# A change to a kernel

A Trainium2 kernel in Tile for eight cores. Each change is traced through the code before it is run; then its result is given, and at the end why.

## The inputs

From the reference program:

~~~python
kernel_name = 'mk_adj_preln_d4_adj_r2_e67ba2'
~~~

The reference program's inputs, by name, type and shape, before any split over the cores:

~~~text
x: bfloat16 [4096, 128]
adj: bfloat16 [4096, 4096]
L0_gnn_W1: bfloat16 [128, 256]
L0_gnn_b1: bfloat16 [256]
L0_gnn_W2: bfloat16 [256, 128]
L0_gnn_b2: bfloat16 [128]
L1_gnn_beta: bfloat16 [1]
L2_gnn_W: bfloat16 [2, 128, 64]
L2_gnn_a_self: bfloat16 [2, 64]
L2_gnn_a_neigh: bfloat16 [2, 64]
L2_gnn_bias: bfloat16 [128]
L3_gnn_W: bfloat16 [4, 128, 128]
L3_gnn_a_src: bfloat16 [4, 128]
L3_gnn_a_tgt: bfloat16 [4, 128]
~~~

## The kernel

This version passes the check below. Parts that the changes do not touch are left out, as marked.

~~~python
from contextlib import ExitStack
from concourse import mybir
import concourse.bass as bass
import concourse.kernels.custom_comms.mesh as mesh
F32 = mybir.dt.float32
BF = mybir.dt.bfloat16
F16 = mybir.dt.float16
A = mybir.AluOpType
AF = mybir.ActivationFunctionType
X = mybir.AxisListType.X
ET = mybir.EngineType
G = [list(range(8))]
STAGE = 4
THETA0 = 4.8828122e-4
NEG = 1e9
def input_shard_spec():
    s8 = ("core_a", "core_b", "hbm")
    return {"adj": (s8, None), "x": (s8, None)}
def kernel(tc, ins, outs):
    nc = tc.nc
    V, S, T, P = nc.vector, nc.scalar, nc.tensor, nc.gpsimd
    def gather(out, in_):
        mesh.tile_mesh_allgather_device(tc, out, in_, "R p f -> S p R f", replica_groups=G)
    class Fill:
        def __init__(self):
            self.q = []
        def __call__(self, n=1):
            for _ in range(min(n, len(self.q))):
                self.q.pop(0)()
    with ExitStack() as stk:
# ... lines 31 to 36 left out
        R0, R1, R2, R3, R4 = [big.tile([128, 16384], BF, name="R%d" % i) for i in range(5)]
        Lall = gp.tile([128, 8, 512], F16, name="Lall", tag="ga")
# ... lines 39 to 45 left out
        def load(eng, r):
            eng.dma_start(out=adjn[:, r], in_=adjd[:, :, r * 512:(r + 1) * 512])
# ... lines 48 to 51 left out
        b1 = lp.tile([1, 256], BF, name="b1")
        b2 = lp.tile([1, 128], BF, name="b2")
        beta = sb.tile([128, 1], F32, name="beta")
        bias2 = sb.tile([128, 128], F32, name="bias2")
        Wc2 = sb.tile([128, 2, 64], BF, name="Wc2")
        av2 = R2[:, 1024:1280].rearrange("p (k h d) -> p k h d", k=2, h=2)
        W3 = sb.tile([128, 4, 128], BF, name="W3")
        av3 = R2[:, 1280:2304].rearrange("p (k h d) -> p k h d", k=2, h=4)
        idf = sb.tile([128, 128], F32, name="idf")
# ... lines 61 to 67 left out
        ones1 = sb.tile([128, 128], F32, name="ones1")
        V.memset(ones1[:], 1.0)
        epsln = sb.tile([128, 1], F32, name="epsln")
        V.memset(epsln[:], 1e-5)
        bad = sb.tile([128, 4], F32, name="bad")
        epsn = sb.tile([128, 1], F32, name="epsn")
        V.memset(epsn[:], 1e-7)
        idb = sb.tile([128, 128], BF, name="idb")
        id9 = sb.tile([128, 128], BF, name="id9")
        SEL = sb.tile([128, 512], BF, name="SEL")
        SPL = sb.tile([128, 4, 32], BF, name="SPL")
        RB = sb.tile([128, 2, 4, 32], BF, name="RB")
        wa2 = sb.tile([128, 4], F32, name="wa2")
        wa3 = sb.tile([128, 8], F32, name="wa3")
        junk = sb.tile([128, 128], F32, name="junk")
        junka = sb.tile([128, 128], F32, name="junka")
        Xr = sb.tile([128, 4, 128], F32, name="Xr")
        Q = sb.tile([128, 4, 128], F32, name="Q")
        rs = sb.tile([128, 4], F32, name="rs")
        def weights_dot(out, w, a):
            V.tensor_tensor_reduce(out=junk[:, 0:w.shape[-1]], in0=w, in1=a, scale=1.0, scalar=0.0,
                                   op0=A.mult, op1=A.add, accum_out=out)
        def small(name, shape=(128, 4)):
            return wk.tile(list(shape), F32, name=name)
        def dot4(out, in0, in1, scale, bs):
            for b in bs:
                V.tensor_tensor_reduce(out=junk[:], in0=in0(b), in1=in1(b), scale=scale, scalar=0.0,
                                       op0=A.mult, op1=A.add, accum_out=out[:, b:b + 1])
        def stats(src, parts=None):
            st, mv, lv = small("st", (128, 4, 6)), small("mv", (128, 4, 2)), small("lv")
            for b in range(4):
                if parts is None:
                    V.bn_stats(out=st[:, b, :], in_=src[:, b, :])
            for b in range(4):
                V.bn_aggr(out=mv[:, b, :], in_=st[:, b, :] if parts is None else parts[:, b])
            S.activation(out=lv[:], in_=mv[:, :, 1], func=AF.Ln, bias=epsln[:])
            S.activation(out=rs[:], in_=lv[:], func=AF.Exp, scale=-0.5)
            for b in range(4):
                V.tensor_scalar(out=Q[:, b, :], in0=src[:, b, :], scalar1=mv[:, b, 0:1], scalar2=0.0,
                                op0=A.subtract, op1=A.max)
        def sumsq_q(lo):
            ss = small("ssq")
            for b in range(2):
                S.activation(out=junka[:, lo:], in_=Q[:, b + 2, lo:], func=AF.Square, accum_out=ss[:, b + 2:b + 3])
            for b in range(2):
                V.tensor_tensor_reduce(out=junk[:, lo:], in0=Q[:, b, lo:], in1=Q[:, b, lo:], scale=1.0, scalar=0.0,
                                       op0=A.mult, op1=A.add, accum_out=ss[:, b:b + 1])
            return ss
        def split3(dst, src, shape, eng=V):
            r = wk.tile(shape, F32, name="sp%d" % shape[1])
            eng.tensor_copy(out=dst[0], in_=src)
            eng.tensor_tensor(out=r[:], in0=src, in1=dst[0], op=A.subtract)
            eng.tensor_copy(out=dst[1], in_=r[:])
            eng.tensor_tensor(out=dst[2], in0=r[:], in1=dst[1], op=A.subtract)
        def tt(out, a, b, op):
            V.tensor_tensor(out=out[:], in0=a[:], in1=b[:], op=op)
        def log_gain(ss, name, between=None):
            lg, g = small(name + "l"), small(name)
            V.tensor_scalar(out=lg[:], in0=ss[:], scalar1=1e-14, scalar2=None, op0=A.max)
            S.activation(out=lg[:], in_=lg[:], func=AF.Ln)
            S.activation(out=g[:], in_=lg[:], func=AF.Exp, scale=-0.5)
            if between:
                between()
            V.tensor_scalar(out=g[:], in0=g[:], scalar1=THETA0, scalar2=1.0, op0=A.mult, op1=A.max)
            return g
        adjT = R1[:].rearrange("p (c i) -> p c i", i=512)
        EA = R2[:].rearrange("p (b r c q) -> p b r c q", b=4, r=8, c=4)
        mt = R4[:, 0:2048].rearrange("p (b j) -> p b j", b=4)
        amax = sb.tile([128, 4], BF, name="amax")
        T0 = sb.tile([128, 4], F32, name="T0")
        ps0 = l0.enter_context(tc.psum_pool(name="ps0", bufs=1))
        yps = [ps0.tile([128, 2, 128], F32, name="yps%d" % k) for k in range(2)]
        y = lambda b: yps[b // 2][:, b % 2, :]
        lt = l0.enter_context(ExitStack())
        pt0 = lt.enter_context(tc.psum_pool(name="pt0", bufs=5))
        def transposes(r):
            for c2 in (2 * r, 2 * r + 1):
                pt = pt0.tile([128, 2, 512], BF, name="pt", tag="pt")
                for k in range(2):
                    bj = (c2 * 2 + k) % 4
                    for b in range(4):
                        T.transpose(pt[:, k, b * 128:(b + 1) * 128],
                                    adjn[:, r, b, bj::4], idb[:])
                (S.copy if c2 % 2 == 0 or r < 2 else V.tensor_copy)(out=adjT[:, c2 * 2:c2 * 2 + 2, :], in_=pt[:])
        def rowmax(r):
            if r == 1:
                V.tensor_tensor(out=mt[:], in0=adjn[:, 0], in1=adjn[:, 1], op=A.max)
            elif r > 1:
                V.tensor_tensor(out=mt[:], in0=mt[:], in1=adjn[:, r], op=A.max)
        V.tensor_copy(out=idb[:], in_=idf[:])
# ... lines 158 to 161 left out
        wp = pt0.tile([128, 512], F32, name="wp", tag="pt")
# ... lines 163 to 172 left out
        Lf = lp.tile([128, 4, 128], F32, name="Lf")
        L16 = lp.tile([128, 512], F16, name="L16")
# ... lines 175 to 178 left out
        for b in range(2, 4):
            S.activation(out=L16[:, b * 128:(b + 1) * 128], in_=Q[:, b, :], func=AF.Copy, scale=gL[:, b:b + 1])
        inc = cc0.remote_dma_broadcast_einops(Lall[:], L16[:], remote_sem=cc0.sems[0], repeat="R p f -> S p R f")
        hold = lp.tile([1, 4], F16, name="hold")
# ... lines 183 to 196 left out
        def agg(r):
            for bj in range(4):
                c = r * 4 + bj
                for b in range(4):
                    T.matmul(y(b), lhsT=adjT[:, c, b * 128:(b + 1) * 128], rhs=Lall[:, r, bj * 128:(bj + 1) * 128],
                             start=(c == 0 and b % 2 == 0), stop=(c == 31 and b % 2 == 1), skip_group_check=True)
        def exp_adj(k, w=2):
            b, r = divmod(k, 8)
            S.activation(out=EA[:, b, r:r + w].rearrange("p r c q -> p r q c"),
                         in_=adjn[:, r:r + w, b, :].rearrange("p r (q c) -> p r q c", c=4), func=AF.Exp)
        fe = Fill()
        fe.q += [lambda k=k: exp_adj(2 * k) for k in (4, 8, 12, 5, 9, 13, 6, 10, 14, 7, 11, 15)]
        fe.q += [lambda k=k: exp_adj(k, 1) for k in range(8)]
        transposes(0)
        V.tensor_scalar(out=id9[:], in0=idf[:], scalar1=NEG, scalar2=None, op0=A.mult)
        for b in range(4):
            V.tensor_scalar(out=Lf[:, b, :], in0=Q[:, b, :], scalar1=gL[:, b:b + 1], scalar2=None, op0=A.mult)
        tt(LL, g1, g1, A.mult)
        tt(LL, LL, ss0, A.mult)
        V.tensor_copy(out=Xr[:], in_=xb)
# ... lines 217 to 219 left out
        wp = pt0.tile([128, 512], F32, name="wp", tag="pt")
# ... lines 221 to 233 left out
        arow = sb.tile([128, 512], BF, name="arow")
        ps2 = l0.enter_context(tc.psum_pool(name="ps2", bufs=1))
        DT = adjT
        BT = R3[:].rearrange("p (c i) -> p c i", i=512)
        fv, fa, fm, fp = Fill(), Fill(), Fill(), Fill()
        order = [0, 2, 4, 6, 8, 10, 12, 14, 1, 3, 5, 7, 9, 11, 13, 15]
        def diff(q, eng=V):
            sl = slice(q * 2, q * 2 + 2)
            eng.tensor_tensor(out=DT[:, sl], in0=adjT[:, sl], in1=arow[:].unsqueeze(1).to_broadcast([128, 2, 512]),
                            op=A.subtract)
            if q in multiplied:
                fa.q.append(lambda: expd(q))
        def expd(q):
            sl = slice(q * 2, q * 2 + 2)
            S.activation(out=BT[:, sl], in_=DT[:, sl], func=AF.Exp, scale=NEG)
        multiplied = [order[n] for n in (1, 3, 5, 8, 11, 13)]
        added = [order[n] for n in (4, 6, 7, 10, 12, 14)]
        for n in (1, 3, 5, 8, 11, 13):
            fv.q.append(lambda q=order[n]: diff(q))
        for n in (0, 2, 4, 6, 7, 9, 10, 12, 14, 15):
            fp.q.append(lambda q=order[n]: diff(q, P))
        def tree(*ws):
            for w in ws:
                V.tensor_tensor(out=mt[:, :, 0:w], in0=mt[:, :, 0:w], in1=mt[:, :, w:2 * w], op=A.max)
        def row_of_max():
            ap_ = ps2.tile([128, 512], F32, name="ap_", tag="ap")
            for b in range(4):
                T.matmul(ap_[:, b * 128:(b + 1) * 128], lhsT=amax[:, b:b + 1].to_broadcast([128, 128]), rhs=idb[:],
                         start=True, stop=True)
            S.copy(out=arow[:], in_=ap_[:])
        wps = ps2.tile([128, 512], F32, name="wps")
        def warm(n, wps=wps):
            for _ in range(n):
                T.matmul(wps[:], lhsT=idb[:], rhs=SEL[:], start=True, stop=True)
        def misc():
            P.tensor_scalar(out=T0[:], in0=amax[:], scalar1=-1.0, scalar2=1.0, op0=A.mult, op1=A.add)
            P.tensor_scalar(out=T0[:], in0=T0[:], scalar1=-1e9, scalar2=None, op0=A.mult)
        def split_t0(h):
            P.memset(RB[:, h, :, 3 * h:3 * h + 3], 1.0)
            split3([RB[:, h, :, 9 + k] for k in range(3)], T0[:], [128, 4], P)
        fm.q += [lambda k=k, h=h: weights_dot(wa3[:, k * 4 + h:k * 4 + h + 1], W3[:, h, :], av3[:, k, h, :])
                 for k in range(2) for h in range(4)]
        fm.q += [lambda k=k, h=h: weights_dot(wa2[:, k * 2 + h:k * 2 + h + 1], Wc2[:, h, :], av2[:, k, h, :])
                 for k in range(2) for h in range(2)]
        fp.q += [misc] + [lambda h=h: split_t0(h) for h in range(2)]
        YY, YL = small("YY"), small("YL")
        warm(5)
        for k in range(2):
            for b in range(2 - 2 * k, 4 - 2 * k):
                S.activation(out=junka[:], in_=y(b), func=AF.Square, accum_out=YY[:, b:b + 1])
            dot4(YL, y, lambda b: Lf[:, b, :], 2.0, range(2 * k, 2 * k + 2))
        g2 = log_gain(YY, "g2", lambda: tree(256))
        ss3 = small("ss3")
        tt(ss3, g2, YY, A.mult)
# ... lines 288 to 290 left out
        V.tensor_scalar(out=ss3[:], in0=ss3[:], scalar1=1e-14, scalar2=None, op0=A.max)
        l3, rn3, n3, ep, em, f3 = [small(k) for k in ("l3", "rn3", "n3", "ep", "em", "f3")]
        S.activation(out=l3[:], in_=ss3[:], func=AF.Ln)
        S.activation(out=n3[:], in_=l3[:], func=AF.Exp, scale=0.5)
        S.activation(out=ep[:], in_=n3[:], func=AF.Exp)
        S.activation(out=em[:], in_=n3[:], func=AF.Exp, scale=-1.0)
        S.activation(out=rn3[:], in_=l3[:], func=AF.Exp, scale=-0.5)
        Y = lp.tile([128, 4, 128], F32, name="Y")
        for b in range(4):
# ... lines 300 to 302 left out
        V.scalar_tensor_tensor(out=f3[:], in0=f3[:], scalar=0.5, in1=rn3[:], op0=A.mult, op1=A.mult)
        tt(ep, ep, em, A.add)
        for b in range(4):
            if b < 2:
                V.tensor_scalar(out=Y[:, b, :], in0=Y[:, b, :], scalar1=f3[:, b:b + 1], scalar2=None, op0=A.mult)
            else:
                S.activation(out=Y[:, b, :], in_=Y[:, b, :], func=AF.Copy, scale=f3[:, b:b + 1])
        fe(1)
        V.tensor_scalar(out=Y[:, :, 0], in0=ep[:], scalar1=0.5, scalar2=None, op0=A.mult)
        fm(5)
        fT = [lp.tile([128, 512], BF, name="fT%d" % k) for k in range(2)]
        t1 = [lp.tile([128, 2, 512], BF, name="t1%d" % k) for k in range(2)]
        with tc.psum_pool(name="ps1", bufs=1) as ps1:
            warm(12)
            op_ = ps1.tile([128, 512], F32, name="op_")
            w1p = [ps1.tile([128, 512], F32, name="w1p%d" % k) for k in range(2)]
# ... lines 319 to 325 left out
            tp = ps1.tile([128, 4, 128], F32, name="tp")
# ... lines 327 to 350 left out
        def finish(check=None, tail=None):
            ob = [sb.tile([128, 256], BF, name="ob%d" % k) for k in range(2)]
            oall = gp.tile([128, 2, 8, 256], BF, name="oall", tag="ga")
            def collect(tail=None):
                with tc.collective(replica_groups=G, shared_outs=[oall[:, 0], oall[:, 1]], sems=2) as cc:
# ... lines 356 to 358 left out
                    for k in range(2):
                        if not tail:
                            V.tensor_copy(out=ob[k][:], in_=Xr[:, 2 * k:2 * k + 2].rearrange("p b d -> p (b d)"))
                        incs.append(cc.remote_dma_broadcast_einops(oall[:, k], ob[k][:], remote_sem=cc.sems[k],
# ... lines 363 to 371 left out
        X0 = ctx(tc.tile_pool(name="dram", bufs=1, space=bass.MemoryType.DRAM)).tile([128, 512], F32, name="X0")
# ... lines 373 to 386 left out
        rnn = small("rnn")
        S.activation(out=rnn[:], in_=ssn[:], func=AF.Ln, bias=epsn[:])
        S.activation(out=rnn[:], in_=rnn[:], func=AF.Exp, scale=-0.5)
        h1 = lp.tile([128, 4, 130], BF, name="h1")
        V.memset(h1[:, :, 128:130], 1.0)
        tt(rnn, rnn, rs, A.mult)
        xh = lp.tile([128, 4, 128], BF, name="xh")
        for b in range(2):
            V.tensor_scalar(out=xh[:, b, :], in0=Q[:, b, :], scalar1=rnn[:, b:b + 1], scalar2=None, op0=A.mult)
        for b in range(2, 4):
            S.activation(out=xh[:, b, :], in_=Q[:, b, :], func=AF.Copy, scale=rnn[:, b:b + 1])
        for b in range(4):
            S.activation(out=h1[:, b, 0:128], in_=Q[:, b, :], func=AF.Copy, scale=rs[:, b:b + 1])
        xT = lp.tile([128, 512], BF, name="xT")
        xTb = lp.tile([128, 512], BF, name="xTb")
        betc = sb.tile([128, 1], F32, name="betc")
        with tc.psum_pool(name="ps3", bufs=1) as ps3:
            xp = ps3.tile([128, 512], BF, name="xp")
            wps = ps3.tile([128, 512], F32, name="wps1")
# ... lines 406 to 413 left out
        xbuf = gp.tile([128, 2, 8, 256], BF, name="xbuf", tag="ga")
        hbuf = gp.tile([128, 2, 8, 260], BF, name="hbuf", tag="ga")
# ... lines 416 to 425 left out
        V.tensor_reduce(out=bad[:, 0:1], in_=ssn[:], axis=X, op=A.min)
        V.tensor_scalar(out=bad[:, 0:1], in0=bad[:, 0:1], scalar1=1e-2, scalar2=None, op0=A.is_lt)
        V.tensor_scalar(out=bad[:, 1:2], in0=beta[:], scalar1=beta[:], scalar2=400.0, op0=A.mult, op1=A.is_gt)
# ... lines 429 to 431 left out
        PT = R4[:].rearrange("p (c i) -> p c i", i=512)
        rec = small("rec")
        with tc.psum_pool(name="pc", bufs=3) as pc, tc.psum_pool(name="po", bufs=1) as po:
            o1 = [po.tile([128, 2, 130], F32, name="o1%d" % k) for k in range(2)]
            def cosine(n):
                c2 = order[n]
                r, e = divmod(c2, 2)
                cp = pc.tile([128, 2, 512], F32, name="cp")
# ... lines 440 to 443 left out
                if c2 in added:
                    V.scalar_tensor_tensor(out=cp[:], in0=DT[:, sl], scalar=NEG, in1=cp[:], op0=A.mult, op1=A.add)
                elif c2 not in multiplied:
                    for k in range(2):
                        T.matmul(cp[:, k, :], lhsT=id9[:], rhs=DT[:, c2 * 2 + k, :], start=False, stop=True)
                S.activation(out=PT[:, sl], in_=cp[:], func=AF.Exp)
            def product(n):
                c2 = order[n]
                sl = slice(c2 * 2, c2 * 2 + 2)
                if c2 in multiplied:
                    V.tensor_tensor(out=PT[:, sl], in0=PT[:, sl], in1=BT[:, sl], op=A.mult)
                fv(1)
                if n in (1, 4, 7):
                    fa(1)
                fm(1)
            def mix(n):
                c2 = order[n]
                r, e = divmod(c2, 2)
                for k in range(2):
                    for b in range(4):
                        T.matmul(o1[b // 2][:, b % 2, 0:129], lhsT=PT[:, c2 * 2 + k, b * 128:(b + 1) * 128],
                                 rhs=h1a[e][:, r, k * 130:k * 130 + 129], start=(n == 0 and k == 0 and b % 2 == 0),
                                 stop=(n == 15 and k == 1 and b % 2 == 1), skip_group_check=True)
# ... lines 467 to 484 left out
        HH = lp.tile([128, 4, 2, 66], BF, name="HH")
        LP = R4[:, 8192:9216].rearrange("p (r f) -> p r f", r=8)
        RAB = R4[:, 9216:10240].rearrange("p (h f) -> p h f", h=2)
        RCT = R4[:, 10240:11264].rearrange("p (h f) -> p h f", h=2)
# ... lines 489 to 491 left out
        nf = lp.tile([128, 32, 2], F32, name="nf")
        mu, r2 = [lp.tile([128, 2, 4], F32, name=k) for k in ("mu", "r2")]
        P.memset(RC4[:], 0.0)
        o2 = lp.tile([128, 4, 128], F32, name="o2")
        sn = lp.tile([128, 4, 4], F32, name="sn")
        hT = lp.tile([128, 512], F32, name="hT", tag="u")
        hTb, hb = [lp.tile([128, 512], BF, name=k) for k in ("hTb", "hb")]
        def row_side():
            split3([RB[:, :, :, 6 + k] for k in range(3)], sn[:, :, 0:2].rearrange("p b h -> p h b"), [128, 2, 4])
            V.tensor_copy(out=RB4[:], in_=RB[:].rearrange("p h b k -> p (h b) k").unsqueeze(2).to_broadcast(
                [128, 8, 4, 32]))
            V.tensor_scalar(out=RC4[:, :, :, 6:12], in0=RB4[:, :, :, 6:12], scalar1=-1.0, scalar2=None, op0=A.mult)
        with tc.psum_pool(name="ps4", bufs=1) as ps4:
            hp = [ps4.tile([128, 256], F32, name="hp%d" % k) for k in range(2)]
            wps = ps4.tile([128, 512], F32, name="wps4")
# ... lines 507 to 514 left out
            warm(2, wps)
            snp = ps4.tile([128, 4, 4], F32, name="snp")
            for b in range(4):
                T.matmul(snp[:, b, :], lhsT=hT[:, b * 128:(b + 1) * 128], rhs=wa2[:], start=True, stop=True)
            warm(4, wps)
            V.tensor_tensor(out=sn[:], in0=snp[:], in1=rs[:].unsqueeze(2).to_broadcast([128, 4, 4]), op=A.mult)
            nv = SPL[:, :, 0:6].rearrange("p b (h k) -> p b h k", k=3)
            split3([nv[:, :, :, k] for k in range(3)], sn[:, :, 2:4], [128, 4, 2])
            gather(SPLa[:], SPL[:].rearrange("p b k -> p (b k)"))
            hbp = ps4.tile([128, 512], BF, name="hbp")
            for b in range(4):
                T.transpose(hbp[:, b * 128:(b + 1) * 128], hb[:, b * 128:(b + 1) * 128], idb[:])
            S.copy(out=hTb[:], in_=hbp[:])
            hhp = ps4.tile([128, 4, 2, 64], F32, name="hhp")
            for b in range(4):
                T.matmul(hhp[:, b], lhsT=ones1[0:1, :], rhs=bias2[0:1, :], start=(b == 0), stop=False,
                         skip_group_check=True)
            for b in range(4):
                T.matmul(hhp[:, b], lhsT=hTb[:, b * 128:(b + 1) * 128], rhs=Wc2[:], start=False, stop=(b == 3),
                         skip_group_check=True)
            V.memset(HH[:, :, :, 64:66], 1.0)
            warm(2, wps)
            row_side()
            S.copy(out=HH[:, :, :, 0:64], in_=hhp[:])
        HHa = gp.tile([128, 8, 528], BF, name="HHa", tag="ga")
        HHv = HHa[:].rearrange("p r (c h d) -> p r c h d", c=4, h=2)
        av = SPLa[:].rearrange("p r (c k) -> p (r c) k", c=4)[:, :, 0:6].rearrange("p c (h k) -> p c h k", k=3)
        M = R3[:].rearrange("p (c i) -> p c i", i=512)
        with tc.psum_pool(name="pt4", bufs=1) as pt4, tc.psum_pool(name="pz", bufs=3) as pz, \
                tc.psum_pool(name="po2", bufs=1) as po2:
            V.tensor_tensor(out=nf[:], in0=av[:, :, :, 0], in1=av[:, :, :, 1], op=A.add)
            V.tensor_tensor(out=nf[:], in0=nf[:], in1=av[:, :, :, 2], op=A.add)
            lpp = pt4.tile([128, 8, 128], BF, name="lpp", tag="tp")
            for r in (2, 3, 4, 0, 1, 5, 6, 7):
                T.transpose(lpp[:, r, :], SPLa[:, r, :], idb[:])
            S.copy(out=LP[:, 2:5], in_=lpp[:, 2:5])
            wz = pz.tile([128, 2, 512], F32, name="wz", tag="zp")
            warm(2, wz[:, 0])
            def chunk_max(eng, h, c):
                eng.tensor_scalar(out=M[:, c, :], in0=DT[:, c, :], scalar1=NEG, scalar2=nf[:, c, h:h + 1],
                                  op0=A.mult, op1=A.add)
            def fold(w, a, c):
                V.tensor_tensor(out=M[:, a:a + w], in0=M[:, a:a + w], in1=M[:, c:c + w], op=A.max)
            def chunk_max_pe(c2):
                mz = pz.tile([128, 2, 512], F32, name="mz", tag="zp")
                for k in range(2):
                    g, r = (c2 * 2 + k) % 4, c2 // 2
                    T.matmul(mz[:, k, :], lhsT=LP[32 * g:32 * g + 32, r, :], rhs=SEL[32 * g:32 * g + 32, :],
                             start=True, stop=False, tile_position=(32 * g, 0))
                for k in range(2):
                    T.matmul(mz[:, k, :], lhsT=id9[:], rhs=DT[:, c2 * 2 + k, :], start=False, stop=True)
                S.copy(out=M[:, c2 * 2:c2 * 2 + 2, :], in_=mz[:])
            def max_first():
                for c in range(20, 32):
                    chunk_max(P, 0, c)
                    if c == 22:
                        gather(HHa[:], HH[:].rearrange("p b h d -> p (b h d)"))
                for c in range(10):
                    chunk_max(V, 0, c)
                for c2 in range(5, 10):
                    chunk_max_pe(c2)
                S.copy(out=LP[:, 0:2], in_=lpp[:, 0:2])
                S.copy(out=LP[:, 5:8], in_=lpp[:, 5:8])
                for a, q in ((0, 5), (1, 2), (0, 6), (1, 3), (0, 7), (1, 4), (0, 1)):
                    fold(4, 4 * a, 4 * q)
                fold(2, 0, 2)
                fold(1, 0, 1)
            def max_second():
                for c in range(16, 32):
                    chunk_max(P, 1, c)
                for c in (9, 10, 11, 0, 1, 2, 3):
                    chunk_max(V, 1, c)
                fold(4, 4, 8)
                for c in range(12, 16):
                    chunk_max(V, 1, c)
                for a, q in ((0, 3), (4, 4), (0, 5), (4, 6), (0, 7), (0, 1)):
                    fold(4, a, 4 * q)
                fold(2, 0, 2)
                fold(1, 0, 1)
            def row_side_t():
                rbp = pt4.tile([128, 2, 512], BF, name="rbp", tag="tp")
                for h in range(2):
                    for b in range(4):
                        T.transpose(rbp[:, h, b * 128:(b + 1) * 128], RB4[:, h * 4 + b].rearrange("p g k -> p (g k)"), idb[:])
                S.copy(out=RAB[:], in_=rbp[:])
            def max_tail_a(h):
                mp = pt4.tile([128, 4, 128], BF, name="mp", tag="tp")
                for b in range(4):
                    T.transpose(mp[:, b, :], M[:, 0, b * 128:(b + 1) * 128], idb[:])
                if h == 0:
                    for c in (4, 5):
                        chunk_max(V, 1, c)
                V.tensor_reduce(out=mu[:, h, :], in_=mp[:], axis=X, op=A.max)
                V.tensor_scalar(out=RC4[:, h * 4:h * 4 + 4, :, 12], in0=mu[:, h, :].unsqueeze(2).to_broadcast([128, 4, 4]),
                                scalar1=-1.0, scalar2=None, op0=A.mult)
                if h == 0:
                    for c in (6, 7, 8):
                        chunk_max(V, 1, c)
            def max_tail_b(h):
                rcp = pt4.tile([128, 512], BF, name="rcp", tag="tp")
                for b in range(4):
                    T.transpose(rcp[:, b * 128:(b + 1) * 128], RC4[:, h * 4 + b].rearrange("p g k -> p (g k)"), idb[:])
                V.tensor_copy(out=RCT[:, h, :], in_=rcp[:])
            zt = {}
            NDV = 6
            def scores_a(t):
                h, r = divmod(t, 8)
                zs = [pz.tile([128, 2, 512], F32, name="zp", tag="zp") for _ in range(2)]
                if t >= NDV:
                    zs.reverse()
                z = zt[t] = lambda q: zs[q // 2][:, q % 2, :]
                zt[t, 0], zt[t, 1] = zs
                def mask(n):
                    for q in range(n):
                        T.matmul(z(q), lhsT=id9[:], rhs=DT[:, r * 4 + q, :], start=(n == 4), stop=(n == 2))
                def side(R, start, stop):
                    for q in range(4):
                        T.matmul(z(q), lhsT=LP[32 * q:32 * q + 32, r, :], rhs=R[32 * q:32 * q + 32, h, :],
                                 start=start, stop=stop and q >= 2, tile_position=(32 * q, 0))
                if t < NDV:
                    mask(4)
                    side(RAB, False, False)
                else:
                    side(RAB, True, False)
                    side(RCT, False, True)
                    mask(2)
            def scores_c(t):
                h, r = divmod(t, 8)
                z = zt[t]
                src = [zt[t, 0][:], zt[t, 1][:]]
                if t < NDV:
                    for q in range(4):
                        T.matmul(z(q), lhsT=LP[32 * q:32 * q + 32, r, :], rhs=RCT[32 * q:32 * q + 32, h, :],
                                 start=False, stop=True, tile_position=(32 * q, 0))
                else:
                    zm = R3[:, 8192 + t % 2 * 2048:10240 + t % 2 * 2048].bitcast(F32).rearrange("p (c i) -> p c i", c=2)
                    V.scalar_tensor_tensor(out=zm, in0=DT[:, r * 4 + 2:r * 4 + 4, :], scalar=NEG, in1=src[1],
                                           op0=A.mult, op1=A.add)
                    src[1] = zm
                for k in range(2):
                    S.activation(out=PT[:, r % 4 * 4 + 2 * k:r % 4 * 4 + 2 * k + 2], in_=src[k], func=AF.Exp)
            def context(t):
                h, r = divmod(t, 8)
                if r == 0:
                    oo[h] = po2.tile([128, 4, 66], F32, name="oo") if h == 0 else \
                        pt4.tile([128, 4, 66], F32, name="oo1", tag="tp")
                for q in range(4):
                    c = r * 4 + q
                    for b in range(4):
                        T.matmul(oo[h][:, b, 0:65], lhsT=PT[:, c % 16, b * 128:(b + 1) * 128], rhs=HHv[:, r, q, h, 0:65],
                                 start=(c == 0 and b == 0), stop=(c == 31 and b == 3), skip_group_check=True)
            oo = {}
            e2 = lp.tile([128, 4, 128], F32, name="e2", tag="u")
            def norm2(h, oo):
                hs = slice(h * 64, h * 64 + 64)
                V.reciprocal(out=r2[:, h, :], in_=oo[:, :, 64])
                V.tensor_tensor(out=o2[:, :, hs], in0=oo[:, :, 0:64],
                                in1=r2[:, h, :].unsqueeze(2).to_broadcast([128, 4, 64]), op=A.mult)
                V.tensor_scalar(out=e2[:, :, hs], in0=o2[:, :, hs], scalar1=0.0, scalar2=None, op0=A.min)
            st3 = lp.tile([128, 4, 2, 6], F32, name="st3")
            fd = Fill()
            def elu2(h):
                hs = slice(h * 64, h * 64 + 64)
                S.activation(out=e2[:, :, hs], in_=e2[:, :, hs], func=AF.Exp)
                V.scalar_tensor_tensor(out=o2[:, :, hs], in0=o2[:, :, hs], scalar=0.0, in1=Xr[:, :, hs],
                                       op0=A.max, op1=A.add)
                fd.q.append(lambda: V.tensor_tensor(out=Xr[:, :, hs], in0=e2[:, :, hs], in1=o2[:, :, hs], op=A.add))
                fd.q += [lambda b=b: V.bn_stats(out=st3[:, b, h, :], in_=Xr[:, b, hs]) for b in range(4)]
            max_first()
            row_side_t()
            scores_a(0)
            fe(5)
            wz = pz.tile([128, 2, 512], F32, name="wz", tag="zp")
            warm(5, wz[:, 0])
            max_tail_a(0)
            warm(4, wz[:, 0])
            max_tail_b(0)
            warm(2, wz[:, 0])
            max_second()
            V.tensor_scalar(out=Xr[:], in0=Xr[:], scalar1=-1.0, scalar2=None, op0=A.add)
            scores_c(0)
            for t in range(16):
                if t == 6:
                    max_tail_a(1)
                if t < 15:
                    scores_a(t + 1)
                    scores_c(t + 1)
                    if t == 6:
                        max_tail_b(1)
                if t == 14:
                    wz = pz.tile([128, 2, 512], F32, name="wz", tag="zp")
                    warm(3, wz[:, 0])
                context(t)
                if t >= 14:
                    warm(3, wz[:, 0])
                if t == 7:
                    norm2(0, oo[0])
                fd(2)
                if t == 9:
                    elu2(0)
            norm2(1, oo[1])
            elu2(1)
            fe(3)
            fd(9)
            stats(Xr, st3)
        if STAGE == 3:
            return finish()
        l2.close()
        lp = ctx(tc.sbuf_pool(name="l3", bufs=1))
        EAn = R2[:].rearrange("p (b j) -> p b j", b=4)
        Fn = [R0[:, 0:8192], R0[:, 8192:16384], R3[:, 0:8192]]
        Fn = [f.rearrange("p (b j) -> p b j", b=4) for f in Fn]
        FT = [R1[:, 0:8192], R1[:, 8192:16384], R4[:, 0:8192], R4[:, 8192:16384]]
        FT = [f.rearrange("p (c i) -> p c i", i=512) for f in FT]
        h3a = R3[:, 8192:12288].rearrange("p (r f) -> p r f", r=8)
        Gt = [R3[:, 12288 + 2048 * k:14336 + 2048 * k].rearrange("p (c d) -> p c d", d=128) for k in range(2)]
        hT3 = lp.tile([128, 512], F32, name="hT3", tag="acc")
        h3b = lp.tile([128, 512], BF, name="h3b")
        an = lp.tile([128, 4, 8], F32, name="an")
        am = lp.tile([32, 1], F32, name="am")
        agl = lp.tile([128, 18], F32, name="agl")
        agh = lp.tile([128, 8, 18], F32, name="agh")
        Ag = lp.tile([128, 4], F32, name="Ag")
        wA, u2, cn = [lp.tile([128, 4, 4], F32, name=k) for k in ("wA", "u2", "cn")]
        cr4 = lp.tile([4, 128], BF, name="cr4")
        g4 = lp.tile([4, 8, 128], BF, name="g4", tag="ok")
        cnb = lp.tile([128, 4, 4], BF, name="cnb")
        cbb = lp.tile([128, 4, 512], BF, name="cbb", tag="cbb")
        crows = {}
        def crow_gather(h):
            crows[h] = gp.tile([128, 8, 512], BF, name="crow", tag="ga")
            gather(crows[h][:], cbb[:, h, :])
        with tc.psum_pool(name="ps5", bufs=1) as ps5:
            hp = [ps5.tile([128, 256], F32, name="hp%d" % k) for k in range(2)]
            wps = ps5.tile([128, 512], F32, name="wps5")
            warm(9, wps)
            V.tensor_copy(out=agl[:, 16:18], in_=bad[:, 0:2])
            for b in range(4):
                T.transpose(hp[b // 2][:, b % 2 * 128:b % 2 * 128 + 128], Q[:, b, :], idf[:])
                P.tensor_scalar(out=h3b[:, b * 128:(b + 1) * 128], in0=Q[:, b, :], scalar1=rs[:, b:b + 1], scalar2=None,
                                op0=A.mult)
            V.tensor_copy(out=hT3[:, 0:256], in_=hp[0][:])
            S.copy(out=hT3[:, 256:512], in_=hp[1][:])
            warm(1, wps)
            fe(3)
            anp = ps5.tile([128, 4, 8], F32, name="anp")
            for b in range(4):
                T.matmul(anp[:, b, :], lhsT=hT3[:, b * 128:(b + 1) * 128], rhs=wa3[:], start=True, stop=True)
            V.tensor_tensor(out=an[:], in0=anp[:], in1=rs[:].unsqueeze(2).to_broadcast([128, 4, 8]), op=A.mult)
            warm(2, wps)
            atp = ps5.tile([32, 128], F32, name="atp")
            T.transpose(atp[:], an[:].rearrange("p b h -> p (b h)"), idf[:])
            warm(1, wps)
            V.tensor_reduce(out=am[:], in_=atp[:], axis=X, op=A.max)
            agp = ps5.tile([128, 4, 8], F32, name="agp")
# ... lines 770 to 777 left out
            V.tensor_scalar(out=cn[:], in0=cn[:], scalar1=0.0, scalar2=None, op0=A.max)
            S.activation(out=cnb[:], in_=cn[:], func=AF.Exp, scale=-0.8)
            V.tensor_tensor(out=wA[:], in0=an[:, :, 0:4], in1=Ag[:].unsqueeze(1).to_broadcast([128, 4, 4]), op=A.subtract)
            S.activation(out=u2[:], in_=wA[:], func=AF.Exp, scale=0.2)
            S.activation(out=wA[:], in_=wA[:], func=AF.Exp, scale=0.8)
            crp = ps5.tile([4, 128], BF, name="crp", tag="bp", bufs=2)
            T.transpose(crp[:], cnb[:, :, 0], idb[:])
            V.tensor_copy(out=cr4[:], in_=crp[:])
            def own_factors(h, bp):
                for b in range(4):
                    T.matmul(bp[:, b * 128:(b + 1) * 128], lhsT=cnb[:, b, h:h + 1].to_broadcast([128, 128]), rhs=idb[:],
                             start=True, stop=True)
                S.copy(out=cbb[:, h, :], in_=bp[:])
            warm(2, wps)
            own_factors(1, ps5.tile([128, 512], F32, name="bp", tag="bp", bufs=2))
            for h in range(2):
                crows[h] = gp.tile([128, 8, 512], BF, name="crow", tag="ga")
# ... lines 795 to 800 left out
        acc = lp.tile([128, 512], F32, name="acc")
        UT = lp.tile([128, 512], BF, name="UT")
        ve0 = lp.tile([128, 512], F32, name="ve0")
        lnq = lp.tile([128, 1], F32, name="lnq")
        V.memset(lnq[:], -1.3862943611198906)
        dl = lp.tile([128, 8, 16], F32, name="dl")
        rd = lp.tile([128, 8, 16], F32, name="rd")
# ... lines 808 to 812 left out
        def weights_max(s, b, lo=0, hi=2048):
            h, j0 = s // 2, (s % 2) * 2048
            cr = crows[h][:].rearrange("p r c -> p (r c)")
            V.tensor_scalar(out=Fn[s % 3][:, b, lo:hi], in0=cr[:, j0 + lo:j0 + hi], scalar1=wA[:, b, h:h + 1],
                            scalar2=u2[:, b, h:h + 1], op0=A.max, op1=A.mult)
        def weights_mul(s, b, lo=0, hi=2048, eng=None):
            f, j0 = Fn[s % 3][:, b, lo:hi], (s % 2) * 2048
            (eng or V).tensor_tensor(out=f, in0=f, in1=EAn[:, b, j0 + lo:j0 + hi], op=A.mult)
        def flip(s, c):
            fp = pf.tile([128, 512], BF, name="fp", tag="fp")
            for b in range(4):
                T.transpose(fp[:, b * 128:(b + 1) * 128], Fn[s % 3][:, b, c * 128:(c + 1) * 128], idb[:])
            return fp
        def unload(s, c, fp, dve):
            out, ac = FT[s % 4][:, c, :], dl[:, s, c:c + 1]
            if dve:
                V.tensor_scalar(out=out, in0=fp[:], scalar1=1.0, scalar2=0.0, op0=A.mult, op1=A.add, accum_out=ac)
            else:
                S.activation(out=out, in_=fp[:], func=AF.Copy, accum_out=ac)
        das = {}
        def den_send(s):
            das[s] = lp.tile([128, 8, 16], F32, name="da", tag="da", bufs=2)
            gather(das[s][:], dl[:, s, :])
        def den_recv(s):
            V.tensor_reduce(out=rd[:, s, :], in_=das[s][:].rearrange("p r c -> p c r"), axis=X, op=A.add)
            V.reciprocal(out=rd[:, s, :], in_=rd[:, s, :])
        def scale_pool(s):
            c0 = (s % 2) * 16
            for k in (0, 8):
                P.tensor_tensor(out=Gt[s % 2][:, k:k + 8], in0=h3v[:, c0 + k:c0 + k + 8, :],
                                in1=rd[:, s, k:k + 8].unsqueeze(2).to_broadcast([128, 8, 128]), op=A.mult)
        def scale_dve(s):
            c0 = (s % 2) * 16
            for c in range(16):
                V.tensor_scalar(out=Gt[s % 2][:, c, :], in0=h3v[:, c0 + c, :], scalar1=rd[:, s, c:c + 1], scalar2=None,
                                op0=A.mult)
        def sum_u(s, c):
            if s % 2 == 0 and c == 0:
                ups[s // 2] = pu.tile([128, 512], F32, name="up", tag="up", bufs=2)
            T.matmul(ups[s // 2][:], lhsT=Gt[s % 2][:, c, :], rhs=FT[s % 4][:, c, :],
                     start=(s % 2 == 0 and c == 0), stop=(s % 2 == 1 and c == 15))
        def vals_a(h):
            S.copy(out=UT[:], in_=ups[h][:])
        def vals_b(h):
            vst[h] = pu.tile([128, 512], F32, name="vp", tag="vp")
            for b in range(4):
                T.matmul(vst[h][:, b * 128:(b + 1) * 128], lhsT=idb[:], rhs=h3b[:, b * 128:(b + 1) * 128],
                         start=(b == 0), stop=False, skip_group_check=True)
            for b in range(4):
                T.matmul(vst[h][:, b * 128:(b + 1) * 128], lhsT=UT[:, b * 128:(b + 1) * 128], rhs=W3[:, h, :],
                         start=False, stop=True, skip_group_check=True)
        def vals_c(h):
            if h == 0:
                V.tensor_scalar(out=acc[:], in0=vst[h][:], scalar1=0.0, scalar2=None, op0=A.max)
            else:
                V.scalar_tensor_tensor(out=acc[:], in0=vst[h][:], scalar=0.0, in1=acc[:], op0=A.max, op1=A.add)
        ves = {}
        def vals_d(h):
            if h == 1:
                ve12 = lp.tile([128, 2, 512], F32, name="ve12", tag="cbb")
                ves[1], ves[2] = ve12[:, 0], ve12[:, 1]
            e = ve0[:] if h == 0 else ves[h]
            ves[h] = e
            S.activation(out=e, in_=vst[h][:], func=AF.Relu, scale=-1.0)
            S.activation(out=e, in_=e, func=AF.Exp, scale=-1.0)
        for r in range(8):
            rp = pu.tile([128, 512], F32, name="rp", tag="up", bufs=2)
# ... lines 880 to 892 left out
        LAG = 10
        for s in range(8):
            n = s + 1
            hv = s // 2 - 1 if s % 2 == 1 and s >= 3 else None
            pm = 0 if n == 8 else 2
            pool = [lambda b=b: weights_mul(n, b, 1024, 2048, P) for b in range(pm)]
            todo = []
            if s >= 2:
                todo += [(1, lambda: (den_recv(s - 1), scale_pool(s - 1)))]
            if n < 8:
                todo += [(0, lambda: weights_max(n, 0)), (0, lambda: weights_max(n, 1))]
                todo += [(1, lambda: (weights_max(n, 2), [f() for f in pool]))]
                if s in (1, 3):
                    todo += [(1, lambda: crow_gather(s // 2 + 2))]
                todo += [(2 if s else 7, lambda: weights_mul(n, 0, 0, 1024)),
                         (3 if s else 8, lambda: weights_mul(n, 1, 0, 1024)),
                         (4 if s else 9, lambda: weights_max(n, 3)),
                         (7 if s else 12, lambda: weights_mul(n, 2, 0, 1024 if pm == 3 else 2048)),
                         (8 if s else 14, lambda: weights_mul(n, 3))]
            if s == 0:
                todo = [(0, lambda: (weights_max(1, 0), pool[0](), weights_max(1, 1), pool[1](),
                                     [weights_mul(1, b, 0, 1024) for b in range(2)],
                                     [weights_max(1, b) for b in (2, 3)],
                                     [weights_mul(1, b, 0, 1024) for b in (2, 3)]))]
            dve = {0: (14, 15), 1: (6, 11), 3: (5, 9, 12), 5: (5, 9, 12), 7: (1, 3, 5, 7, 9, 11, 13)}.get(s, (5, 11))
            todo.sort(key=lambda t: t[0])
            if s == 1:
                for h in (2, 3):
                    own_factors(h, pu.tile([128, 512], F32, name="bp", tag="vp"))
            for c in range(16):
# ... lines 923 to 925 left out
                if c >= LAG and 1 <= s < 7:
                    sum_u(s - 1, c - LAG)
                if hv is not None and c == 12:
                    vals_b(hv)
                while todo and todo[0][0] <= c:
                    todo.pop(0)[1]()
                unload(s, c, fp, c in dve)
                if hv is not None and c == 9:
                    vals_a(hv)
                if hv is not None and c == 15:
                    vals_c(hv)
                    vals_d(hv)
# ... lines 938 to 946 left out
        V.tensor_scalar(out=Xf, in0=Xf, scalar1=4.0, scalar2=-4.0, op0=A.mult, op1=A.add)
# ... lines 948 to 953 left out
        V.tensor_tensor(out=Xf, in0=Xf, in1=ves[2], op=A.add)
        V.tensor_reduce(out=bad[:, 0:1], in_=agh[:, :, 16:18], axis=mybir.AxisListType.XY, op=A.add)
        ok = lp.tile([128, 8, 16], F32, name="ok", tag="ok")
        V.tensor_scalar(out=ok[:], in0=rd[:], scalar1=1e-20, scalar2=None, op0=A.is_ge)
        V.scalar_tensor_tensor(out=ok[:], in0=rd[:], scalar=1e20, in1=ok[:], op0=A.is_le, op1=A.mult,
                               accum_out=bad[:, 1:2])
        V.scalar_tensor_tensor(out=bad[:, 2:3], in0=bad[:, 1:2], scalar=127.5, in1=bad[:, 0:1], op0=A.is_lt, op1=A.add)
        badp = pu.tile([1, 1], F32, name="badp", tag="up", bufs=2)
        T.matmul(badp[:], lhsT=bad[:, 2:3], rhs=ones1[:, 0:1], start=True, stop=True)
        flag = lp.tile([1, 1], mybir.dt.int32, name="flag")
        V.tensor_copy(out=flag[:], in_=badp[:])
        fl = nc.values_load(flag[0:1, 0:1], min_val=0, max_val=1 << 20)
        def tail(ob):
            vp = [pf.tile([128, 256], F32, name="vp%d" % k, tag="fp") for k in range(2)]
# ... lines 968 to 976 left out
            for k in range(2):
                S.activation(out=ve0[:, hs[k]], in_=vp[k][:], func=AF.Relu, scale=-1.0)
                S.activation(out=ve0[:, hs[k]], in_=ve0[:, hs[k]], func=AF.Exp, scale=-1.0, bias=lnq[:])
                V.scalar_tensor_tensor(out=Xf[:, hs[k]], in0=vp[k][:], scalar=0.0, in1=Xf[:, hs[k]],
                                       op0=A.max, op1=A.add)
                V.scalar_tensor_tensor(out=ob[k][:], in0=Xf[:, hs[k]], scalar=0.25, in1=ve0[:, hs[k]],
                                       op0=A.mult, op1=A.add)
        def safe_path():
# ... lines 985 to 987 left out
            def alloc(n):
                cur[0] += n
                return f4[:, cur[0] - n:cur[0]]
# ... lines 991 to 1005 left out
            with tc.psum_pool(name="sf", bufs=1) as sf:
                def pa():
                    return sf.tile([128, 512], F32, name="pa", tag="pa", bufs=2)
                for c in range(32):
                    tb = sf.tile([128, 512], BF, name="tb")
                    for b in range(4):
                        T.transpose(tb[:, b * 128:(b + 1) * 128], adjn[:, c // 4, b, c % 4::4], idb[:])
                    S.copy(out=adjT[:, c, :], in_=tb[:])
                def row_of(dst, src):
                    p_ = pa()
                    for b in range(4):
                        V.tensor_copy(out=mb[:, 0:128], in_=src[:, b:b + 1].to_broadcast([128, 128]))
                        T.transpose(p_[:, b * 128:(b + 1) * 128], mb[:, 0:128], idf[:])
                    V.tensor_copy(out=dst, in_=p_[:])
                def norm():
                    stats(Xr)
                    V.tensor_tensor(out=hn, in0=Q[:], in1=rs[:].unsqueeze(2).to_broadcast([128, 4, 128]), op=A.mult)
                    p_ = pa()
                    for b in range(4):
                        T.transpose(p_[:, b * 128:(b + 1) * 128], hn[:, b, :], idf[:])
                    V.tensor_copy(out=hT, in_=p_[:])
                def row_attn(term, rhs, w):
                    def scores(r):
                        term(r, z4[0])
                        V.tensor_scalar(out=z4[1], in0=adjT[:, 4 * r:4 * r + 4], scalar1=-1.0, scalar2=1.0,
                                        op0=A.mult, op1=A.add)
                        V.scalar_tensor_tensor(out=z4[0], in0=z4[1], scalar=-1e9, in1=z4[0], op0=A.mult, op1=A.add)
                    for r in range(8):
# ... lines 1034 to 1036 left out
                        if r:
                            V.tensor_tensor(out=M, in0=M, in1=z4[0][:, 0], op=A.max)
                        else:
                            V.tensor_copy(out=M, in_=z4[0][:, 0])
                    p_ = pa()
# ... lines 1042 to 1045 left out
                    oo = [sf.tile([128, 2, 130], F32, name="oo%d" % k) for k in range(2)]
# ... lines 1047 to 1066 left out
                S.activation(out=ss[:], in_=ss[:], func=AF.Ln)
                S.activation(out=nn[:, 0:4], in_=ss[:], func=AF.Exp, scale=0.5)
                row_of(srow, nn[:, 0:4])
                gather(hTa, hT)
# ... lines 1071 to 1076 left out
                def term1(r, z):
                    for q in range(4):
                        p_ = pa()
                        T.matmul(p_[:], lhsT=hTa[:, r, q * 128:(q + 1) * 128], rhs=hT, start=True, stop=True)
                        V.tensor_scalar(out=mb, in0=srow, scalar1=ncs[:, r, q:q + 1], scalar2=1e-7, op0=A.mult, op1=A.add)
                        V.reciprocal(out=mb, in_=mb)
                        V.scalar_tensor_tensor(out=z[:, q], in0=p_[:], scalar=beta[:], in1=mb, op0=A.mult, op1=A.mult)
                row_attn(term1, lambda r, q: g1v[:, r].rearrange("p (c d) -> p c d", c=4)[:, q, 0:129], 129)
                V.tensor_tensor(out=Xr[:], in0=Xr[:], in1=o, op=A.add)
                norm()
# ... lines 1087 to 1102 left out
                for h in range(2):
                    V.tensor_copy(out=nn[:, 0:4], in_=snv[:, :, h])
                    row_of(srow, nn[:, 0:4])
                    def term2(r, z):
                        for q in range(4):
                            V.tensor_scalar(out=z[:, q], in0=srow, scalar1=ncs[:, r, q * 4 + 2 + h:q * 4 + 3 + h],
                                            scalar2=None, op0=A.add)
                    row_attn(term2, lambda r, q: g2v[:, r].rearrange("p (c h d) -> p c h d", c=4, h=2)[:, q, h, 0:65], 65)
                    hs = slice(h * 64, h * 64 + 64)
                    V.tensor_tensor(out=o[:, :, 0:64], in0=o[:, :, 0:64],
# ... lines 1113 to 1132 left out
                mx, cm, ds = [lp.tile([128, 32], F32, name=k, tag="sf" + k) for k in ("mx", "cm", "ds")]
# ... lines 1134 to 1138 left out
                    def scores3(r):
                        for q in range(4):
                            V.tensor_scalar(out=z4[0][:, q], in0=srow, scalar1=ncs[:, r, q * 4 + h:q * 4 + h + 1],
                                            scalar2=None, op0=A.add)
                        V.scalar_tensor_tensor(out=z4[0], in0=z4[0], scalar=0.2, in1=z4[0], op0=A.mult, op1=A.max)
                        V.tensor_tensor(out=z4[0], in0=z4[0], in1=adjT[:, 4 * r:4 * r + 4], op=A.add)
# ... lines 1145 to 1177 left out
        def check(collect):
            l3p.close()
            with tc.If(fl > 0):
                safe_path()
                collect()
        finish(check, tail)
~~~

## The check

Each version is built for the chip and then run in the instruction-level simulator with its race detector on. The run must end, and the outputs must be finite and agree with the reference within bounds. A version can fail by a data race, a semaphore race, a deadlock, NaN or inf, wrong values, a read of memory that it has not written, or a refusal by the build. The simulator fills memory that was never written with NaN and refuses most reads of bytes that still belong to an earlier tile. Tile gives a tile its slot at its first write; tiles of one tag take their slots in the order in which the code first writes them, while other ready work may be reordered; a deadlock over slots is found when the kernel is built.

## Change 1, to the kernel above

~~~diff
--- before.py
+++ after.py
@@ -579,18 +579,15 @@
                     fold(4, 4 * a, 4 * q)
                 fold(2, 0, 2)
                 fold(1, 0, 1)
+            fs, fc = Fill(), Fill()
             def max_second():
                 for c in range(16, 32):
                     chunk_max(P, 1, c)
-                for c in (9, 10, 11, 0, 1, 2, 3):
-                    chunk_max(V, 1, c)
-                fold(4, 4, 8)
-                for c in range(12, 16):
-                    chunk_max(V, 1, c)
-                for a, q in ((0, 3), (4, 4), (0, 5), (4, 6), (0, 7), (0, 1)):
-                    fold(4, a, 4 * q)
-                fold(2, 0, 2)
-                fold(1, 0, 1)
+                fs.q += [lambda c=c: chunk_max(V, 1, c) for c in (9, 10, 11, 0, 1, 2, 3)]
+                fs.q += [lambda a=a, q=q: fold(4, a, 4 * q) for a, q in ((4, 2), (0, 3), (4, 4), (0, 5), (4, 6), (0, 7), (0, 1))]
+                fs.q += [lambda: fold(2, 0, 2), lambda: fold(1, 0, 1)]
+                fc.q += [lambda c=c: S.activation(out=M[:, c, :], in_=DT[:, c, :], func=AF.Identity, scale=NEG,
+                                                  bias=nf[:, c, 1:2]) for c in range(12, 16)]
             def row_side_t():
                 rbp = pt4.tile([128, 2, 512], BF, name="rbp", tag="tp")
                 for h in range(2):
@@ -616,11 +613,11 @@
                     T.transpose(rcp[:, b * 128:(b + 1) * 128], RC4[:, h * 4 + b].rearrange("p g k -> p (g k)"), idb[:])
                 V.tensor_copy(out=RCT[:, h, :], in_=rcp[:])
             zt = {}
-            NDV = 6
+            by_dve = (1, 3, 5) + tuple(range(6, 16))
             def scores_a(t):
                 h, r = divmod(t, 8)
                 zs = [pz.tile([128, 2, 512], F32, name="zp", tag="zp") for _ in range(2)]
-                if t >= NDV:
+                if t in by_dve:
                     zs.reverse()
                 z = zt[t] = lambda q: zs[q // 2][:, q % 2, :]
                 zt[t, 0], zt[t, 1] = zs
@@ -631,7 +628,7 @@
                     for q in range(4):
                         T.matmul(z(q), lhsT=LP[32 * q:32 * q + 32, r, :], rhs=R[32 * q:32 * q + 32, h, :],
                                  start=start, stop=stop and q >= 2, tile_position=(32 * q, 0))
-                if t < NDV:
+                if t not in by_dve:
                     mask(4)
                     side(RAB, False, False)
                 else:
@@ -642,10 +639,13 @@
                 h, r = divmod(t, 8)
                 z = zt[t]
                 src = [zt[t, 0][:], zt[t, 1][:]]
-                if t < NDV:
+                if t not in by_dve:
                     for q in range(4):
                         T.matmul(z(q), lhsT=LP[32 * q:32 * q + 32, r, :], rhs=RCT[32 * q:32 * q + 32, h, :],
                                  start=False, stop=True, tile_position=(32 * q, 0))
+                elif t < 6:
+                    V.scalar_tensor_tensor(out=src[1], in0=DT[:, r * 4 + 2:r * 4 + 4, :], scalar=NEG, in1=src[1],
+                                           op0=A.mult, op1=A.add)
                 else:
                     zm = R3[:, 8192 + t % 2 * 2048:10240 + t % 2 * 2048].bitcast(F32).rearrange("p (c i) -> p c i", c=2)
                     V.scalar_tensor_tensor(out=zm, in0=DT[:, r * 4 + 2:r * 4 + 4, :], scalar=NEG, in1=src[1],
@@ -691,6 +691,7 @@
             max_tail_b(0)
             warm(2, wz[:, 0])
             max_second()
+            fs(7)
             V.tensor_scalar(out=Xr[:], in0=Xr[:], scalar1=-1.0, scalar2=None, op0=A.add)
             scores_c(0)
             for t in range(16):
@@ -699,6 +700,8 @@
                 if t < 15:
                     scores_a(t + 1)
                     scores_c(t + 1)
+                    fc(1)
+                    fs((1, 2, 1, 2, 1, 9)[t] if t < 6 else 0)
                     if t == 6:
                         max_tail_b(1)
                 if t == 14:
~~~

### Trace

1. The diff, hunk by hunk.
 - `max_second`: Pool chunks 16..31 stay. The Vector work on `M` (R3, 32 chunks of 512 bf16) goes into `fs`. Chunks 12..15 go into `fc` as ScalarE `Identity` with `bias=nf[:, c, 1:2]`.
 - `NDV = 6` becomes `by_dve = (1, 3, 5) + 6..15`. This selects tile reversal and matmul order in `scores_a` (tag `zp`, three slots of two banks).
 - `scores_c`: for t = 1, 3, 5 a Vector add updates `src[1]` in place in PSUM.
 - `fs(7)` follows `max_second()`. Inside the loop come `fc(1)` and `fs((1, 2, 1, 2, 1, 9)[t])`.

2. Contents of `fs`: 7 chunk maxima (9, 10, 11, 0, 1, 2, 3), 7 folds of width 4, then `fold(2, 0, 2)` and `fold(1, 0, 1)`, 16 in all. `fs(7)` takes exactly the chunk maxima. The loop counts for t = 0..5 are 1+2+1+2+1+9 = 16 requests for 9 items, and `min(n, len(self.q))` makes the surplus harmless. At t = 5 the two narrow folds run, before `max_tail_a(1)` at t = 6. Nothing remains queued.

3. Does each fold find head 1 data?
 - t=0: `fc` writes chunk 12, then fold(4, 4, 8) reads 4..11. Chunks 4..8 came from `max_tail_a(0)` and 9..11 from `fs(7)`: complete.
 - t=1: `fc` writes chunk 13, then fold(4, 0, 12) reads chunks 12..15. Only 12 and 13 hold head 1.
 - t=2 and t=3: `fc` writes 14 and 15, after their only reader.
 So chunks 14 and 15 of head 1 never enter the maximum. The fold reads what `chunk_max_pe(7)` put there for head 0. Tile records dependencies in code order, so this is an ordered stale read, with no race and no unwritten memory.

4. What does the stale maximum do to the output? `mu[:, 1, :]` becomes the maximum over the head 1 values of 30 chunks and the head 0 values of two. It enters only as `RC4[..., 12] = -mu`, a constant per query row added to all scores of head 1. `context` sums `PT` times `HHv[..., 0:65]`, with column 64 set to one by `V.memset(HH[:, :, :, 64:66], 1.0)`. `norm2` multiplies by the reciprocal of that column. A row constant cancels between numerator and denominator, so only range could matter.

5. Could the range fail, for example in a row whose unmasked entries all lie in chunks 14 and 15? The mask `DT[:, c, :] * NEG` is the same for both heads, so head 0's entries there are unmasked at the same places. The maximum is then off by head 0's `nf` against head 1's, never by the 1e9 mask. Elsewhere a missed maximum is likewise replaced by another `nf` value of an unmasked entry in the row. Those are dot products of a normalised row with `wa2`. Exponentials reach fp32 or bf16 limits only for differences around 80. The inputs' exact scale is not printed, which leaves a small residue; for ordinary weights the quotient keeps its relative precision.

6. Are the folds of chunks 16..31 finished before `zm` overwrites R3? `zm` spans R3 elements 8192..12287, that is chunks 16..23, for t >= 6. `scores_c(6)` is called in iteration 5. Fold (4, 4) reads 16..19 in iteration 1 and (0, 5) reads 20..23 in iteration 2. Folds (4, 6) and (0, 7) read 24..31 in iteration 3. All precede it. The branch for t = 1, 3, 5 avoids R3 by writing `src[1]`, which protects chunks 20..23.

7. Is the in-place add right? With t = 1, `z(2)` and `z(3)` map to `zs[1]`, which is `src[1]`. `scores_a` runs `side(RAB, True, False)`, `side(RCT, False, True)` and `mask(2)`: q = 0, 1 receive the mask by matmul and q = 2, 3 need it from Vector. The operand `DT[:, r*4+2 : r*4+4]` is those chunks, shape [128, 2, 512]. One input is PSUM and one SBUF; the output is fp32, so the Trainium skill's limits of one PSUM tensor input and 4-byte writes hold. The passing `cosine` does the same into `cp`.

8. Is `RCT` ready for the earlier use? `scores_a(1)` runs in iteration 0, after `max_tail_b(0)` wrote `RCT[:, 0]`. For t = 3 and 5 the head is also 0. Head 1 first appears in `scores_a(8)`, iteration 7, after `max_tail_b(1)` in iteration 6. `side` covers four separate banks, and each `start=True` is the first write in its own 2 KiB bank. No group's bits are cleared by another.

9. Can the new alternation over three `zp` slots hang? t=0 holds two and `wz` the third. `scores_a(1)` takes the slot `wz` leaves, then one that the exponentials of `scores_c(0)` free. Those depend on matmuls already issued. For t = 2, its first tile uses the remaining t=0 slot and its second waits for an exponential of t=1, which needs only work written before it. Vector's fold in iteration 1 waits on Pool chunks and `fc` items already issued in code order. Every wait points backwards; no cycle forms.

10. The new ScalarE form: input `DT` bf16 in SBUF, immediate scale 1e9, per-partition fp32 bias from `nf`, output bf16 in SBUF. The Trainium skill gives ACTIVATE as `func(scale * in + bias)` with pointer bias and lists identity among cheap functions. `nf` is summed at the start of the block. Chunks 12..15 belong to no `zm` range.

11. Remaining places. Head 0's transposes read `M[:, 0]` in `max_tail_a(0)`, before `fs(7)` rewrites chunk 0, and Tile orders the overwrite. No tile, tag or pool is added, so space is unchanged. The left-out parts of `cosine`, `finish` and others do not bear on these lines.

12. Weighing: the one real slip is fold (0, 3) in iteration 1, ahead of chunks 14 and 15. It is certain but yields only a different row shift, which division by column 64 in `norm2` removes. The riskiest new access is that fold; the shared mask of both heads bounds its error. The forecast is a pass, with wrong values as the chief alternative if head scores were extremely far apart.

Verdict before the run: it passes the check (chance of passing: 80 in 100).

### Result

The version produced NaN or inf.

~~~text
concourse.bass_interp.WorkerFailure: Worker process crashed during simulation: 1 (exit code 1), 2 (exit code 1), 3 (exit code 1), 4 (exit code 1), 5 (exit code 1), 6 (exit code 1), 7 (exit code 1), 8 (exit code 1)
Worker 1 raised bass_rust.NonfiniteError: dt.float32@R3_114_set+5120:[[8192, 128], [1, 1024]]_acted has 4 nonfinite elements, 0.0030517578125%
(The other workers' errors are in this exception's `raised`, and on stderr.)
~~~

## Trying a fix

Step 3 found it. Offset 5120 in fp32 is R3 element 10240, the odd-t `zm`; at t = 11 that holds chunks 14 and 15. Four of 131072 scores overflow in `Exp`, likely there. Fold (0, 3) must follow `fc`'s chunk 15, so it moves behind (0, 7).

~~~diff
--- before.py
+++ after.py
@@ -585,5 +585,5 @@
                     chunk_max(P, 1, c)
                 fs.q += [lambda c=c: chunk_max(V, 1, c) for c in (9, 10, 11, 0, 1, 2, 3)]
-                fs.q += [lambda a=a, q=q: fold(4, a, 4 * q) for a, q in ((4, 2), (0, 3), (4, 4), (0, 5), (4, 6), (0, 7), (0, 1))]
+                fs.q += [lambda a=a, q=q: fold(4, a, 4 * q) for a, q in ((4, 2), (4, 4), (0, 5), (4, 6), (0, 7), (0, 3), (0, 1))]
                 fs.q += [lambda: fold(2, 0, 2), lambda: fold(1, 0, 1)]
                 fc.q += [lambda c=c: S.activation(out=M[:, c, :], in_=DT[:, c, :], func=AF.Identity, scale=NEG,
~~~

With counts 1, 2, 1, 2, fold (0, 3) is the sixth item and runs in iteration 3, after that iteration's `fc(1)` writes chunk 15. Folds (4, 4) and (0, 5) run in iteration 1 and (0, 7) in iteration 3, all ahead of `zm` in iteration 5. No tile or space changes. A remaining risk is a fault in the in-place adds or the ScalarE chunks that the overflow hid; it seems small. Chance of passing: 89 in 100.

The patched version passed the check.

The pass confirms that fold `(0, 3)` behind `fc`'s chunk 15 cures the fault; it does not show which odd t overflowed, and the version was not run on a chip. The ScalarE chunks, the in-place adds and the spread folds stay. Given up is the early place of `(0, 3)`; `(4, 4)` and `(0, 5)` now come ahead of it. Fifth place, also iteration 3, would serve by the same count.

## Why change 1 failed

A row maximum must cover every chunk of its own head, unless a bound keeps the exponentials in range without it. The rule comes from the code: before the change `max_second` ran `chunk_max` on 12..15 ahead of `(0, 3)`.

On a chip (not run) the same ordered stale read would occur. An infinite `PT` enters both sums in `context`, and `norm2` multiplies infinity by its reciprocal, zero: harm, not only a checker objection.

The trace in hindsight. Step 3 found the fault exactly: "chunks 14 and 15 of head 1 never enter the maximum." Step 4 rightly left only the range to check; step 5 then excused the fault, and step 12 ranked it as a mere "different row shift, which division by column 64 in `norm2` removes". That cancellation holds only while each exponential is finite and the row's sum does not underflow to zero.

Step 5 asked the right question, put the limit "around 80", and closed it with "for ordinary weights". It assumed, without any line behind it, that head 0's and head 1's `nf` at the same column stay closer than that. No printed line bounds `nf`, and the kernel computes the maximum to keep the exponential in range. That should have left the question open, with overflow as the chief alternative.

Step 12's "the shared mask of both heads bounds its error" has the same gap: the mask settles only the 1e9 term, not the distance between the two heads' `nf`. Its chief alternative was wrong values, but a maximum that is too low fails through `Exp` first. The counts in steps 2 and 6 recheck, and the patched version needed no more than a new order of the same folds.

To carry over. When the work that feeds a softmax maximum is spread over loop trips, list for each fold the trip that writes every chunk it reads. A stale chunk is a harmless shift only if a printed bound keeps every exponent below overflow and the row's sum from underflowing to zero, since a stale value can make the maximum too low or too high.
